# A change to a kernel

A Trainium2 kernel in raw Bass. Each change is traced through the code before it is run; then its result is given, and at the end why.

## The inputs

From the reference program:

~~~python
kernel_name = 'mk_xattn_ffn_d4_seqx_r8_7de162'
~~~

The reference program's inputs, by name, type and shape:

~~~text
x: float32 [16, 64, 256]
ctx_2048: float32 [16, 64, 256]
L0_xattn_w: float32 [256]
L0_xattn_u: float32 [256]
L0_ffn_W_gate: float32 [16, 256]
L0_ffn_W_qkv: float32 [768, 256]
L1_xattn_wq: float32 [256, 256]
L1_xattn_bq: float32 [256]
L1_xattn_wkv: float32 [512, 256]
L1_xattn_bkv: float32 [512]
L1_xattn_wp: float32 [256, 256]
L1_xattn_bp: float32 [256]
L1_ffn_input2: float32 [256, 256]
L1_ffn_scale: float32 []
L1_ffn_scale1: float32 []
L2_ffn_w_gate_up: float32 [2048, 256]
L2_ffn_w_proj: float32 [256, 1024]
L3_ffn_gate_w: float32 [8, 256]
L3_ffn_w1: float32 [8, 896, 256]
L3_ffn_w2: float32 [8, 256, 896]
L3_ffn_w3: float32 [8, 896, 256]
~~~

## The kernel

This version passes the check below. Parts that the changes do not touch are left out, as marked.

~~~python
from contextlib import ExitStack
import concourse.bass as bass
from concourse import mybir
F32 = mybir.dt.float32
BF16 = mybir.dt.bfloat16
I32 = mybir.dt.int32
U32 = mybir.dt.uint32
ALU = mybir.AluOpType
ACT = mybir.ActivationFunctionType
AX = mybir.AxisListType
P = 128
B, T, D = 16, 64, 256
N = B * T
NT = N // P
KC = D // P
H = 16
HD = D // H
HC = P // HD
NEG = -1e38
MASKED = -1e30
MAGIC = 1.5 * 2.0 ** 23
DH = 8
UNITS = N // DH
TU = P // DH
RING = 4
BEHIND = 13
F8_MAX = 448.0
ONES_BF16 = 0x3F803F80
F32_EPS = 2.0 ** -23
H6 = 4 * D
GROUP = 64
# ... lines 32 to 37 stand in the diff
        self.eng, self.sem, self.n = eng, sem, 0
    def link(self, ins):
        self.n = self.n + 1
        ins.then_inc(self.sem, 1)
        self.eng.wait_ge(self.sem, self.n)
def program(nc, x, ctx_2048, ctx_channels, L0_xattn_w, L0_xattn_u, L0_ffn_W_gate, L0_ffn_W_qkv, L1_xattn_wq, L1_xattn_bq,
            L1_xattn_wkv, L1_xattn_bkv, L1_xattn_wp, L1_xattn_bp, L1_ffn_input2, L1_ffn_scale, L1_ffn_scale1,
            L2_ffn_w_gate_up, L2_ffn_w_proj, L3_ffn_gate_w, L3_ffn_experts, out):
    with ExitStack() as ctx:
        def sb(name, shape, dt=F32):
            return ctx.enter_context(nc.sbuf_tensor(name, shape, dt))
        def sem(name):
            return ctx.enter_context(nc.semaphore(name))
        class Signals(dict):
            def __init__(self, stage):
                self.stage = stage
            def __missing__(self, name):
                self[name] = sem(self.stage + name)
                return self[name]
        X = sb("X", [P, NT * D])
        XN = sb("XN", [P, NT * D])
        ident = sb("ident", [P, P])
        identb = sb("identb", [P, P], BF16)
        stats = sb("stats", [P, NT * 6])
        meanvar = sb("meanvar", [P, NT * 2])
        vareps = sb("vareps", [P, NT])
        rstd = sb("rstd", [P, NT])
        half_neg = sb("half_neg", [P, NT])
        WORDS = 8 * 21 * 256
        region = sb("region", [P, WORDS])
        top = [WORDS]
        def carve(*shape, dt=F32, at=None):
# ... lines 70 to 72 left out
            words = n if dt in (F32, I32, U32) else (n + 1) // 2
# ... lines 74 to 76 left out
            assert at >= 0, "the shared region is full"
# ... lines 78 to 88 left out
        def ps(b, lo=0, hi=512):
            return bank[b // 2][:, 512 * (b % 2) + lo:512 * (b % 2) + hi]
# ... lines 91 to 108 left out
        s_xn = sem("norm_ready")
# ... lines 110 to 145 left out
        wide = sb("wide", [P, 22 * D])
# ... lines 147 to 163 left out
        q1 = XN[:, :].bitcast(BF16)
# ... lines 165 to 169 left out
        OALL = [wide[:, N * (2 + j):N * (3 + j)].rearrange("p (q d) -> p q d", d=D) for j in range(2)]
        NUM5 = [wide[:, 4 * N + D * j:4 * N + D * j + D] for j in range(2)]
        DEN5 = [wide[:, 4 * N + 2 * D + D * j:4 * N + 3 * D + D * j] for j in range(2)]
        low5 = top[0]
        n_dram = nc.dram_tensor("channel_maxima", (NT, 3 * TU * KC, P), BF16, kind="Internal").ap()
        o_dram = nc.dram_tensor("channel_values", (NT, 4, P, D), F32, kind="Internal").ap()
        c_dram = nc.dram_tensor("ctx_parts", (5, DH, UNITS, D), BF16, kind="Internal").ap()
        q_dram = nc.dram_tensor("norm_parts", (3, DH, UNITS, D), BF16, kind="Internal").ap()
# ... lines 178 to 184 left out
        def beside(n, dt=F32):
            words = n if dt == F32 else n // 2
            t_at[0] += words
            assert t_at[0] <= low5
# ... lines 189 to 194 left out
        traw = [wide[:, TCH * j:TCH * j + TCH] for j in range(2)]
# ... lines 196 to 203 left out
        H6B = [carve(H6) for _ in range(2)]
        HT6 = [carve(H6) for _ in range(2)]
        h6sq = carve(H6)
        ssq, sinv = carve(NT), carve(NT)
        s_tern = Signals("ternary_")
        top[0] = WORDS - 2 * NT * D
        C1 = carve(NT * D)
        PR7 = [carve(4, D) for _ in range(2)]
        VT7 = [carve(4, T) for _ in range(2)]
        nmax7, sum7 = carve(2, 4), carve(2, 4)
        s_batch = Signals("batch_")
        gwT = wide[:, 5 * P * KC * 4 - KC * E8:5 * P * KC * 4].rearrange("p (c e) -> p c e", c=KC)
        XT8 = wide[:, 0:KC * N].rearrange("p (c t) -> p c t", c=KC)
        at8 = [KC * N]
        def small(*shape, dt=F32):
            n = 1
            for q in shape:
                n *= q
            ap = wide[:, at8[0]:at8[0] + n]
            at8[0] += n
            if dt != F32:
                ap = ap.bitcast(dt)
            return ap.rearrange("p (a b) -> p a b", a=shape[0]) if len(shape) == 2 else ap
        route = {n: small(NT, E8) for n in ("lg", "ex", "pr", "m", "key", "o1", "o2", "p2", "cnt", "tot", "inc", "pos", "sel")}
        rc = {n: small(NT) for n in ("mx", "z", "rz", "m1", "m2", "k", "den", "n", "nt", "end", "base", "posf", "ones")}
        cnt_b = small(NT * E8 // 2).bitcast(BF16)
        before = small(P // 2).bitcast(BF16)
        onesb = small(P // 2).bitcast(BF16)
        before_f = small(P)
        reset = small(E8, NT)
        rev8 = small(E8)
        tile_no = small(SLOTS)
# ... lines 236 to 244 stand in the diff
        yb = [wide[:, 4 * D + D * j:5 * D + D * j] for j in range(2)]
        silu8 = wide[:, 6 * D:6 * D + I8]
# ... lines 247 to 254 stand in the diff
            e.bn_stats(stats[:, 6 * i:6 * i + 6], X[:, D * i:D * i + D])
        def vec_norm(e, ch, s, first=0):
            if s and s != 5:
                e.wait_ge(x_done, NT * s)
            if not s:
                e.wait_ge(s_loaded["x"], 16)
            for i in range(first, NT):
                if s == 5:
                    e.wait_ge(x_done, NT * (s - 1) + i + 1)
                last = e.bn_stats(stats[:, 6 * i:6 * i + 6], X[:, D * i:D * i + D])
            ch.link(last)
            for i in range(NT):
                last = e.bn_aggr(meanvar[:, 2 * i:2 * i + 2], stats[:, 6 * i:6 * i + 6])
            ch.link(last)
            e.tensor_scalar(vareps[:, :], meanvar[:, 1:2 * NT:2], 1e-5, None, ALU.add).then_inc(s_var, 1)
            e.wait_ge(s_rstd, s + 1)
            for i in range(NT):
                e.tensor_scalar(XN[:, D * i:D * i + D], X[:, D * i:D * i + D], meanvar[:, 2 * i:2 * i + 1],
                                rstd[:, i:i + 1], ALU.subtract, ALU.mult).then_inc(s_xn, 1)
        def pool_norm(e, s):
            e.wait_ge(s_var, s + 1)
            e.tensor_tensor(rstd[:, :], vareps[:, :], half_neg[:, :], ALU.pow).then_inc(s_rstd, 1)
        def quantise(e, ch, src, dst, sc):
            ch.link(e.tensor_reduce(sc[:, 0:1], src, AX.X, ALU.max, apply_absolute_value=True))
            ch.link(e.tensor_scalar(sc[:, 1:2], sc[:, 0:1], 1.0 / 127.0, 1e-8, ALU.mult, ALU.max))
            ch.link(e.reciprocal(sc[:, 2:3], sc[:, 1:2]))
            ch.link(e.tensor_scalar(dst, src, sc[:, 2:3], 127.0, ALU.mult, ALU.min))
            ch.link(e.tensor_scalar(dst, dst, -127.0, MAGIC, ALU.max, ALU.add))
            return e.tensor_scalar(dst, dst, MAGIC, sc[:, 1:2], ALU.subtract, ALU.mult)
        def round_f8(e, ch, v, m, out_):
            ch.link(e.tensor_scalar(m.bitcast(U32), v.bitcast(U32), 0x7F800000, None, ALU.bitwise_and))
            ch.link(e.tensor_scalar(m, m, 2.0 ** -6, 1.5 * 2.0 ** 20, ALU.max, ALU.mult))
            ch.link(e.tensor_tensor(v, v, m, ALU.add))
            ch.link(e.tensor_tensor(v, v, m, ALU.subtract))
            ch.link(e.tensor_scalar(m, v, F8_MAX, -F8_MAX, ALU.min, ALU.max))
            ch.link(e.tensor_tensor(m, v, m, ALU.subtract))
            ch.link(e.tensor_scalar(m, m, 3e38, 0.0, ALU.mult, ALU.mult))
            return e.tensor_tensor(out_, v, m, ALU.add)
        def split3(e, ch, src, rest, parts):
            ch.link(e.tensor_copy(parts[0], src))
            ch.link(e.tensor_tensor(rest, src, parts[0], ALU.subtract))
            ch.link(e.tensor_copy(parts[1], rest))
            ch.link(e.tensor_tensor(rest, rest, parts[1], ALU.subtract))
# ... lines 298 to 304 left out
        def pool_attention(e, ch, s):
            def kbd(i):
                if i >= 2:
                    e.wait_ge(s_att["scores_made"], NT * s + i - 1)
                for c in range(1 if s == 0 else KC):
                    src = kTs if s == 0 else KT[:, c, P * i:P * i + P]
                    last = e.tensor_tensor(KBD[i % 2][c], src.unsqueeze(1).broadcast_to([P, HC, P]),
                                           headmask.unsqueeze(2).broadcast_to([P, HC, P]), ALU.mult)
                last.then_inc(s_att["key_blocks"], 1)
            if s == 0:
                for t in range(NT + 1):
# ... lines 316 to 318 left out
                    if t < NT:
# ... lines 320 to 322 left out
                        e.tensor_copy(krep, SEL[:, t, 0:HD].unsqueeze(1).broadcast_to([P, HC, HD])).then_inc(s_att["key_repeated"], 1)
# ... lines 324 to 332 left out
        def pe_attention(e, s, token_to_channel):
# ... lines 334 to 344 left out
            if s == 0:
                token_to_channel(XN, 0, s_xn, NT)
            else:
# ... lines 348 to 361 left out
                token_to_channel(XN, 0, s_att["norm_quantised"], 0)
# ... lines 363 to 444 left out
            if s == 1:
                token_to_channel(XN, 0, s_att["out_quantised"], 0)
# ... lines 447 to 452 left out
        def act_attention(e, ch, s, leave, turned):
# ... lines 454 to 460 left out
            if s == 1:
                leave(QT, 4, s_att["q_in_psum"], s_att["q_ready"], bqcol, base=4)
# ... lines 463 to 516 left out
        def vec_attention(e, ch, s):
            vec_norm(e, ch, s + 1, (0, NT - 1)[s])
            if s == 1:
                e.wait_ge(s_xn, NT * (s + 2))
                amax, scale, inv = (gate[:, j, 0:NT] for j in range(3))
                ch.link(e.tensor_reduce(amax, XN[:, :].rearrange("p (t d) -> p t d", d=D), AX.X, ALU.max,
# ... lines 523 to 525 left out
                for i in range(NT):
                    xi = XN[:, D * i:D * i + D]
                    last = e.tensor_scalar(xi, xi, inv[:, i:i + 1], 127.0, ALU.mult, ALU.min)
                ch.link(last)
                ch.link(e.tensor_scalar(XN[:, :], XN[:, :], -127.0, MAGIC, ALU.max, ALU.add))
                for i in range(NT):
                    xi = XN[:, D * i:D * i + D]
                    e.tensor_scalar(xi, xi, MAGIC, scale[:, i:i + 1], ALU.subtract, ALU.mult)\
                        .then_inc(s_att["norm_quantised"], 1)
                vec_f8_weights(e, ch)
            def select(i):
# ... lines 537 to 544 left out
                e.tensor_reduce(nmx[:, 0:1], lg, AX.X, ALU.max, negate=True).then_inc(s_att["gates_read"], 1)
# ... lines 546 to 548 left out
                ch.link(e.tensor_reduce(gate[:, 5, 1:2], gate[:, 1, :], AX.X, ALU.max))
                ch.link(e.tensor_scalar(gate[:, 2, :], gate[:, 1, :], gate[:, 5, 1:2], None, ALU.is_equal))
                ind = gate[:, 2, :].unsqueeze(2).broadcast_to([P, H, HD])
# ... lines 552 to 558 left out
                ch.link(e.tensor_reduce(SEL[:, i, :].rearrange("p (s d) -> p s d", d=HD),
                                        tmp.rearrange("p (s h d) -> p s d h", h=H, d=HD), AX.X, ALU.add))
                e.tensor_scalar(SEL[:, i, HD:2 * HD], SEL[:, i, HD:2 * HD], gate[:, 5, 2:3], None, ALU.mult).then_inc(s_att["kv_selected"], 1)
            def shift(i):
# ... lines 563 to 566 left out
                ch.link(e.tensor_reduce(gate[:, 6, :], src, AX.X, ALU.max))
                if i >= 2:
                    e.wait_ge(s_att["probs_ready"], NT * s + i - 1)
                e.tensor_tensor(SS[i % 2].rearrange("p (h m) -> p h m", m=T), src,
                                gate[:, 6, :].unsqueeze(2).broadcast_to([P, H, T]), ALU.subtract).then_inc(s_att["scores_shifted"], 1)
# ... lines 572 to 576 left out
            def normalise(i):
                e.wait_ge(s_att["values_made"], NT * s + i + 1)
                o = ps(4 + i % 2, 0, H * (HD + 1)).rearrange("p (h d) -> p h d", d=HD + 1)
                ch.link(e.reciprocal(rec.unsqueeze(2), o[:, :, HD:HD + 1]))
                dst = OA[:, i, :]
                ins = e.tensor_tensor(dst.rearrange("p (h d) -> p h d", d=HD), o[:, :, 0:HD],
                                      rec.unsqueeze(2).broadcast_to([P, H, HD]), ALU.mult)
                ins.then_inc(s_att["out_normalised"], 1)
                e.wait_ge(s_att["out_normalised"], NT * s + i + 1)
                if s == 0:
                    xi = X[:, D * i:D * i + D]
# ... lines 588 to 590 left out
                else:
                    quantise(e, ch, dst, XN[:, D * i:D * i + D], gate[:, 7, 0:4]).then_inc(s_att["out_quantised"], 1)
# ... lines 593 to 599 left out
            if s == 1:
                for i in range(NT):
                    xi = X[:, D * i:D * i + D]
                    if i == 0:
                        for j in range(NT):
                            xj = X[:, D * j:D * j + D]
# ... lines 606 to 611 left out
        def vec_f8(e, ch):
            vec_norm(e, ch, 3, NT - 1)
            e.wait_ge(s_xn, 4 * NT)
            for hf in range(2):
                cols = slice(N * hf, N * hf + N)
                ch.link(e.tensor_scalar(f8a, XN[:, cols], fsc[:, 0:1], None, ALU.mult))
                ch.link(round_f8(e, ch, f8a, f8b, q1[:, cols]))
                e.wait_ge(s_dve, ch.n)
                e.sem_inc(s_f8["norm_rounded"], 1)
            for i in range(NT):
                e.wait_ge(s_f8["projected"], i + 2 - i % 2)
                xi = X[:, D * i:D * i + D]
# ... lines 624 to 679 left out
        def sp_stack_q(e, i):
            e.wait_ge(s_chan[f"norm_parts_stored{i % RING}"], 16 * 3 * (i // RING + 1))
            src = q_dram[:, :, TU * i:TU * i + TU, :].rearrange("j k u d -> (j k) (u d)")
            e.dma_start(QS[i % RING][0:ROWS, :, :].rearrange("p u d -> p (u d)"),
                        src.unsqueeze(0).broadcast_to([3, 3 * DH, TU * D])).then_inc(s_chan[f"stacked{i % RING}"], 16)
            e.dma_start(QS[i % RING][ROWS:ROWS + 3, :, :], fill5[0:3, :].rearrange("p (u d) -> p u d", d=D))\
                .then_inc(s_chan[f"stacked{i % RING}"], 16)
        def sp_channel(e):
            def store(i):
                if i < NT:
                    e.wait_ge(s_chan["norm_split"], i + 1)
                    sp_parts(e, i, q_dram, qpart, s_chan[f"norm_parts_stored{i % RING}"])
# ... lines 692 to 698 left out
            store(0)
            store(1)
            for i in range(RING):
                stack(i)
                store(i + 2)
            for i in range(NT + 2):
# ... lines 705 to 710 left out
                store(i + RING + 2)
# ... lines 712 to 726 left out
        def pool_context_parts(e, ch, h_):
# ... lines 728 to 731 left out
            e.sem_inc(s_chan["ctx_split"], 1)
        def pool_blank_keys(e, ch, i):
            if i == 0:
                e.wait_ge(s_chan["ctx_parts_stored"], 16 * 5 * NT)
            if i < RING:
                ch.link(e.memset(KS[i][64:P, :, :].rearrange("p u d -> p (u d)").bitcast(U32), 0))
            elif i == RING:
                ch.link(e.memset(fill5[0:32, :].bitcast(U32), 0))
            elif i == RING + 1:
                ch.link(e.memset(fill5[32:64, :].bitcast(U32), ONES_BF16))
                e.sem_inc(s_chan["fill_ready"], 1)
        def pool_channel(e, ch):
            e.wait_ge(x_done, 3 * NT)
            e.wait_ge(s_rstd, 4)
            for r in range(RING):
                ch.link(e.memset(QS[r][64:P, :, :].rearrange("p u d -> p (u d)").bitcast(U32), 0))
            e.sem_inc(s_chan["query_blanks"], 1)
            ch.link(e.memset(VT1[:, :, :, DH:2 * DH], 1.0))
            ch.link(e.memset(VT1[:, :, UNITS, 0:DH], 1.0))
            e.sem_inc(s_chan["value_columns"], 1)
# ... lines 752 to 853 left out
        def split_q(e, ch, i, rest):
            e.wait_ge(s_xn, 4 * NT + i + 1)
            cols = slice(D * i, D * i + D)
            split3(e, ch, XN[:, cols], rest, [q[:, cols] for q in qpart]).then_inc(s_chan["norm_split"], 1)
# ... lines 858 to 865 left out
        def add_values(e, ch, i):
            e.wait_ge(s_chan["sums_inverted"], i + 1)
            ch.link(e.tensor_tensor(NUM5[i % 2], NUM5[i % 2], DEN5[i % 2], ALU.mult))
            xi = X[:, D * i:D * i + D]
            e.tensor_tensor(xi, xi, NUM5[i % 2], ALU.add).then_inc(x_done, 1)
        def vec_channel(e, ch):
# ... lines 872 to 877 left out
            def maxima(w):
                i = w // TP5
                for u in range(2):
# ... lines 881 to 885 left out
                    e.tensor_reduce(nmax[i % 2][:, at_:at_ + KC], ps(u).rearrange("p (c n) -> p c n", c=KC), AX.X, ALU.max,
# ... lines 887 to 904 left out
        def later(w, n):
            return not isinstance(w, int) or w >= n
# ... lines 907 to 910 left out
        def spread(ap):
            return ap.unsqueeze(2).broadcast_to([P, TCH // GROUP, GROUP])
# ... lines 913 to 927 left out
        def vec_ternary_weights(e, ch, c):
# ... lines 929 to 935 left out
            ch.link(e.tensor_reduce(tscale[:, g], by_group(w), AX.X, ALU.add, apply_absolute_value=True))
# ... lines 937 to 940 left out
            e.tensor_tensor(by_group(tneg[c % 2]), by_group(w), spread(tlow[:, g]), ALU.is_lt).then_inc(s_tern["weights_signs"], 1)
        def pool_ternary_weights(e, ch, c):
# ... lines 943 to 945 left out
            ch.link(e.tensor_tensor(pos, pos, neg, ALU.subtract))
            ch.link(e.tensor_tensor(by_group(pos), by_group(pos), spread(tscb[:, g]), ALU.mult))
            ch.link(e.tensor_tensor(pos, pos, w, ALU.subtract))
# ... lines 949 to 956 left out
        def vec_ternary(e, ch):
# ... lines 958 to 978 left out
            def add(i):
                e.wait_ge(s_tern["projected"], i + 1)
                e.wait_ge(s_tern["rms_inverted"], i + 1)
                xi = X[:, D * i:D * i + D]
# ... lines 983 to 1025 left out
        def pe_ternary(e, token_to_channel):
# ... lines 1027 to 1035 left out
            token_to_channel(XN, 0, s_xn, 5 * NT)
# ... lines 1037 to 1069 left out
        def pe_batch(e):
            e.wait_ge(s_batch["ctx_masked"], 1)
            e.wait_ge(s_xn, 7 * NT)
            def scores(i):
                if i >= 2:
                    e.wait_ge(s_batch["probs_ready"], i - 1)
                for b in range(2):
                    for ec in range(KC):
                        last = e.matmul(bank[i % 2][:, 512 * b + D * ec:512 * b + D * ec + D],
                                        (C, C1)[b][:, D * i + P * ec:D * i + P * ec + P], XN[:, D * i:D * i + D],
# ... lines 1080 to 1101 left out
        def vec_batch(e, ch):
            vec_norm(e, ch, 6, NT - 1)
            def maxima(i):
                e.wait_ge(s_batch["scores_made"], i + 1)
                if i >= 2:
                    e.wait_ge(s_batch["probs_ready"], i - 1)
                ch.link(e.tensor_reduce(nmax7[:, i % 2, :], bank[i % 2][:, :].rearrange("p (j d) -> p j d", d=D), AX.X,
                                        ALU.max, negate=True))
                e.tensor_scalar(nmax7[:, i % 2, :], nmax7[:, i % 2, :], D ** -0.5, None, ALU.mult).then_inc(s_batch["maxima_ready"], 1)
            def weigh(i):
                e.wait_ge(s_batch["probs_ready"], i + 1)
                if i >= 2:
                    e.wait_ge(s_batch["values_made"], i - 1)
                ch.link(e.reciprocal(sum7[:, i % 2, :], sum7[:, i % 2, :]))
                for b in range(2):
                    for ec in range(KC):
                        j = 2 * b + ec
                        last = e.tensor_scalar(VT7[i % 2][:, j, :], CT[:, ec, P * i + T * b:P * i + T * b + T],
                                               sum7[:, i % 2, j:j + 1], None, ALU.mult)
                last.then_inc(s_batch["values_weighed"], 1)
            def add(i):
                e.wait_ge(s_batch["values_made"], i + 1)
                xi = X[:, D * i:D * i + D]
                e.tensor_tensor(xi, xi, ps(4 + i % 2, 0, D), ALU.add).then_inc(x_done, 1)
                if i >= 1:
                    tile_stats(e, 7, i - 1)
            for t in range(NT + 3):
                for fn, lag in ((weigh, 1), (maxima, 0), (add, 3)):
                    if 0 <= t - lag < NT:
                        fn(t - lag)
        def sp_experts(e):
            e.wait_ge(x_done, 6 * NT)
            e.dma_start(gwT, L3_ffn_gate_w).then_inc(s_moe["router_loaded"], 16)
            for x8 in range(E8):
# ... lines 1136 to 1153 stand in the diff
            last = first + (SLOTS - first) // 2 * 2
            def step(w, par, check):
                for fn, lag in fns:
                    if not check or 0 <= w - lag < SLOTS:
                        fn(w - lag, (par - lag) % 2)
            for w in range(first):
                step(w, w % 2, True)
            with e.Fori(first, last, 2) as w:
                step(w, 0, False)
                step(w + 1, 1, False)
            for w in range(last, SLOTS + most):
# ... lines 1165 to 1172 stand in the diff
            ch.link(e.tensor_copy(before, before_f))
            ch.link(e.memset(onesb, 1.0))
            ch.link(e.memset(reset, 1.0))
            ch.link(e.memset(reset[:, :, 0:1], 0.0))
# ... lines 1177 to 1196 stand in the diff
            wide_e = [P, NT, E8]
            def per_tile(a):
                return a.unsqueeze(2).broadcast_to(wide_e)
# ... lines 1200 to 1206 stand in the diff
            e.wait_ge(s_moe["logits_exp"], 1)
            ch.link(e.tensor_reduce(v["z"], r["ex"], AX.X, ALU.add))
            ch.link(e.reciprocal(v["rz"], v["z"]))
            ch.link(e.tensor_tensor(r["pr"], r["ex"], per_tile(v["rz"]), ALU.mult))
            for src, m, o in (("pr", "m1", "o1"), ("p2", "m2", "o2")):
                ch.link(e.tensor_reduce(v[m], r[src], AX.X, ALU.max))
                ch.link(e.tensor_tensor(r["m"], r[src], per_tile(v[m]), ALU.is_equal))
                ch.link(e.tensor_tensor(r["key"], r["m"], per_expert(rev8), ALU.mult))
                ch.link(e.tensor_reduce(v["k"], r["key"], AX.X, ALU.max))
                ch.link(e.tensor_tensor(r[o], r["key"], per_tile(v["k"]), ALU.is_equal))
                if o == "o1":
                    ch.link(e.scalar_tensor_tensor(r["p2"], r["o1"], -2.0, r["pr"], ALU.mult, ALU.add))
            e.tensor_tensor(cnt_b.rearrange("p (t e) -> p t e", e=E8), r["o1"], r["o2"], ALU.add).then_inc(s_moe["choices_made"], 1)
            ch.link(e.tensor_tensor(v["den"], v["m1"], v["m2"], ALU.add))
            ch.link(e.reciprocal(v["den"], v["den"]))
            e.tensor_tensor(weight8[:, 0, :], v["m1"], v["den"], ALU.mult)
            ch.link(e.tensor_tensor(weight8[:, 1, :], v["m2"], v["den"], ALU.mult))
            e.wait_ge(s_moe["ranks_made"], 1)
            ch.link(e.tensor_copy(r["tot"], ps(6, 64, 128).rearrange("p (t e) -> p e t", e=E8)))
            ch.link(e.tensor_tensor_scan(r["inc"].rearrange("p a b -> p (a b)"), reset.rearrange("p a b -> p (a b)"),
                                         r["tot"].rearrange("p a b -> p (a b)"), 0.0, ALU.mult, ALU.add))
            ch.link(e.tensor_tensor(r["cnt"], r["inc"], r["tot"], ALU.subtract))
            ch.link(e.tensor_scalar(v["nt"], r["inc"][:, :, NT - 1], 1.0 / P, (P - 1) / (2.0 * P), ALU.mult, ALU.add))
            ch.link(e.tensor_scalar(v["nt"], v["nt"], MAGIC, None, ALU.add))
            ch.link(e.tensor_scalar(v["nt"], v["nt"], MAGIC, None, ALU.subtract))
            ch.link(e.tensor_tensor_scan(v["end"], v["ones"], v["nt"], 0.0, ALU.mult, ALU.add))
            ch.link(e.tensor_tensor(v["base"], v["end"], v["nt"], ALU.subtract))
            ch.link(e.tensor_scalar(v["base"], v["base"], float(P), None, ALU.mult))
            ch.link(e.tensor_tensor(r["pos"], ps(6, 0, 64).rearrange("p (t e) -> p t e", e=E8),
                                    r["cnt"].rearrange("p e t -> p t e"), ALU.add))
# ... lines 1237 to 1250 stand in the diff
                for hf in range(2):
                    cols = slice(I8 // 2 * hf, I8 // 2 * (hf + 1))
                    e.wait_ge(s_moe["silu_ready"], 2 * s + hf + 1)
                    e.tensor_tensor(HB8[par][:, cols], silu8[:, cols], bank[hf][:, 512:512 + I8 // 2], ALU.mult)\
                        .then_inc(s_moe["hidden_ready"], 1)
            def hidden_T(s, par):
                e.wait_ge(s_moe["hidden_turned"], s + 1)
                if later(s, 2):
                    e.wait_ge(s_moe["down_made"], s - 1)
                e.tensor_copy(HT8[par][:, 512:I8], bank[2][:, 512:I8]).then_inc(s_moe["hidden_T_vector"], 1)
            def result(s, par):
                e.wait_ge(s_moe["down_made"], s + 1)
                if later(s, 2):
                    e.wait_ge(s_moe[f"results_stored{par}"], 8 * (s - par))
# ... lines 1265 to 1271 stand in the diff
        def act_experts(e, turned):
# ... lines 1273 to 1279 stand in the diff
                    e.wait_ge(s_moe["gate_up_made"], 2 * s - 2)
                e.activation(xbT[par], ps(6, 0, D), ACT.Copy).then_inc(s_moe["rows_T_ready"], 1)
            def gate_silu(s, par):
                for hf in range(2):
                    e.wait_ge(s_moe["gate_up_made"], 2 * s + hf + 1)
                    if later(s, 1):
                        e.wait_ge(s_moe["hidden_ready"], 2 * s + hf - 1)
                    e.activation(silu8[:, I8 // 2 * hf:I8 // 2 * (hf + 1)], bank[hf][:, 0:I8 // 2], ACT.Silu)\
                        .then_inc(s_moe["silu_ready"], 1)
            def hidden_T(s, par):
                e.wait_ge(s_moe["hidden_turned"], s + 1)
                if later(s, 2):
# ... lines 1292 to 1297 stand in the diff
            e.wait_ge(s_moe["router_loaded"], 16)
            for i in range(NT):
                for c in range(KC):
                    last = e.matmul(ps(5, E8 * i, E8 * i + E8), XT8[:, c, P * i:P * i + P], gwT[:, c, :], start=(c == 0),
                                    stop=(c == KC - 1))
            last.then_inc(s_moe["logits_in_psum"], 1)
# ... lines 1304 to 1309 stand in the diff
                e.wait_ge(s_moe[f"rows_in{par}"], 8 * (s - par) + 16)
                if later(s, 1):
                    e.wait_ge(s_moe["rows_T_ready"], s)
                for c in range(KC):
                    last = e.transpose(ps(6, P * c, P * c + P), xb[par][:, P * c:P * c + P], ident[:, :])
                last.then_inc(s_moe["rows_turned"], 1)
            def expert(s):
                return e.value_load(etab[0:1, bass.ds(s, 1)], min_val=0, max_val=(E8 - 1) * ESIZE)
            def gate_up(s, par):
                off = expert(s)
                e.wait_ge(s_moe["rows_T_ready"], s + 1)
                hw = I8 // 2
                for hf in range(2):
                    if later(s, 1):
                        e.wait_ge(s_moe["hidden_ready"], 2 * s + hf - 1)
                    for c in range(KC):
                        for gu in range(2):
                            last = e.matmul(bank[hf][:, 512 * gu:512 * gu + hw], xbT[par][:, P * c:P * c + P],
                                            region[:, bass.ds(off + (2 * gu + c) * I8 + hw * hf, hw)],
                                            start=(c == 0), stop=(c == KC - 1))
                    last.then_inc(s_moe["gate_up_made"], 1)
            def hidden_T(s, par):
                e.wait_ge(s_moe["hidden_ready"], 2 * s + 2)
                if later(s, 1):
                    e.wait_ge(s_moe["hidden_T_scalar"], s)
                    e.wait_ge(s_moe["hidden_T_vector"], s)
                for k in range(I8 // P):
                    last = e.transpose(bank[2][:, P * k:P * k + P], HB8[par][:, P * k:P * k + P], ident[:, :])
                last.then_inc(s_moe["hidden_turned"], 1)
            def down(s, par):
                off = expert(s)
                e.wait_ge(s_moe["hidden_T_scalar"], s + 1)
                e.wait_ge(s_moe["hidden_T_vector"], s + 1)
                if later(s, 1):
                    e.wait_ge(s_moe["results_ready"], s)
                for k in range(I8 // P):
                    last = e.matmul(ps(7, 0, D), HT8[par][:, P * k:P * k + P],
                                    region[:, bass.ds(off + 4 * I8 + D * k, D)], start=(k == 0), stop=(k == I8 // P - 1))
                last.then_inc(s_moe["down_made"], 1)
            slot_steps(e, [(rows_T, 0), (down, 3), (hidden_T, 2), (gate_up, 1)])
        block = ctx.enter_context(nc.Block())
        @block.sync
        def _(e):
            e.dma_start(X[:, :].rearrange("p (t d) -> p t d", d=D),
                        x.rearrange("(t b) s d -> (b s) t d", b=2)).then_inc(s_loaded["x"], 16)
            for dst, src in ((ucol, L0_xattn_u), (wcol, L0_xattn_w), (bqcol, L1_xattn_bq), (bkcol, L1_xattn_bkv[0:D])):
                e.dma_start(dst, src.rearrange("(c p) -> p c", p=P), allow_slow_non_contiguous=True).then_inc(s_loaded["cols"], 16)
            for dst, src in ((bvrow, L1_xattn_bkv[D:2 * D]), (bprow, L1_xattn_bp)):
                e.dma_start(dst, src.partition_broadcast(P)).then_inc(s_loaded["cols"], 16)
            e.dma_start(wq_raw, L1_xattn_wq.rearrange("(r p) d -> p r d", p=P)).then_inc(s_loaded["wqp"], 16)
            e.dma_start(wp_raw, L1_xattn_wp.rearrange("(r p) d -> p r d", p=P)).then_inc(s_loaded["wqp"], 16)
            e.dma_start(C.rearrange("p (t d) -> p t d", d=D),
                        ctx_2048.rearrange("(t b) s d -> (b s) t d", b=2)).then_inc(s_loaded["ctx"], 16)
            e.dma_start(CT, ctx_channels).then_inc(s_loaded["ctxT"], 16)
            e.dma_start(wqkvT, L0_ffn_W_qkv).then_inc(s_loaded["wqkv"], 16)
            e.dma_start(wgT, L0_ffn_W_gate).then_inc(s_loaded["wqkv"], 16)
            e.dma_start(wkvT, L1_xattn_wkv).then_inc(s_loaded["wkv"], 16)
            for i in range(NT // 2):
                sp_context_parts(e, i)
            e.wait_ge(x_done, NT)
            e.dma_start(q2_raw, L1_ffn_input2.rearrange("(c p) d -> p c d", p=P)).then_inc(s_f8["weights_loaded"], 16)
            e.dma_start(fsc[:, 0:1], L1_ffn_scale.unsqueeze(0).partition_broadcast(P)).then_inc(s_f8["weights_loaded"], 16)
            e.dma_start(fsc[:, 1:2], L1_ffn_scale1.unsqueeze(0).partition_broadcast(P)).then_inc(s_f8["weights_loaded"], 16)
            for i in range(NT // 2, NT):
                sp_context_parts(e, i)
# ... lines 1375 to 1380 stand in the diff
                e.dma_start(out_tiles[i], X[:, D * i:D * i + D]).then_inc(s_out, 16)
            e.wait_ge(s_out, 16 * NT)
        @block.gpsimd
        def _(e):
            ch = Chain(e, s_pool)
            e.memset(half_neg[:, :], -0.5)
            ch.link(e.memset(ident[:, :], 0.0))
            ch.link(e.affine_select(out=ident[:, :], in_=ident[:, :], compare_op=ALU.not_equal, fill=1.0, base=0,
                                    pattern=[[-1, P]], channel_multiplier=1))
            e.tensor_copy(identb[:, :], ident[:, :]).then_inc(s_ident, 1)
            e.wait_ge(s_loaded["cols"], 96)
            ch.link(e.tensor_scalar(nucol, ucol, -1.0, None, ALU.mult))
            ch.link(e.tensor_scalar(nwcol, wcol, -1.0, None, ALU.mult))
            for c in range(KC):
                ch.link(e.tensor_copy(DEC[c][:, 0:N], wcol[:, c:c + 1].broadcast_to([P, N])))
                e.memset(DEC[c][:, 0:N:T], NEG).then_inc(s_dec, 1)
            pool_norm(e, 0)
            pool_context_parts(e, ch, 0)
            e.wait_ge(s_loaded["ctxT"], 16)
            for c in range(KC):
                e.wait_ge(s_e1, c + 1)
                ch.link(e.tensor_tensor(EV[c][:, 0:N], E[c][:, 0:N], CT[:, c, :], ALU.mult))
                e.wait_ge(s_scan, c + 1)
                ch.link(e.tensor_tensor(DEN[c][:, 0:N], A[c][:, 0:N], QS_[c][:, 0:N], ALU.mult))
                e.tensor_tensor(DEN[c][:, 0:N], DEN[c][:, 0:N], E[c][:, 0:N], ALU.add).then_inc(s_den, 1)
            e.wait_ge(x_done, 1 * NT)
            ch.link(e.memset(headmask, 1.0))
            ch.link(e.affine_select(out=headmask, in_=headmask, compare_op=ALU.is_ge, fill=0.0, base=0,
                                    pattern=[[-HD, HC]], channel_multiplier=1))
            ch.link(e.affine_select(out=headmask, in_=headmask, compare_op=ALU.is_ge, fill=0.0, base=HD - 1,
                                    pattern=[[HD, HC]], channel_multiplier=-1))
            ch.link(e.iota(revh, [[-1, H]], base=H, channel_multiplier=0, allow_small_or_imprecise_dtypes=True))
            ch.link(e.memset(causal_f, 0.0))
            for b in range(2):
                ch.link(e.affine_select(out=causal_f[T * b:T * b + T, :], in_=causal_f[T * b:T * b + T, :],
                                        compare_op=ALU.is_ge, fill=MASKED, base=0, pattern=[[-1, T]],
                                        channel_multiplier=1))
            ch.link(e.tensor_copy(causal, causal_f.unsqueeze(1).broadcast_to([P, HC, T])))
# ... lines 1419 to 1437 left out
        def _(e):
            e.wait_ge(s_ident, 1)
            def token_to_channel(src, first, ready, base):
                for g in range(2 * KC):
                    c, hf = g % KC, g // KC
                    e.wait_ge(ready, base + 4 * (hf + 1))
# ... lines 1444 to 1448 left out
            token_to_channel(XN, 4, s_xn, 0)
# ... lines 1450 to 1476 left out
        def _(e):
            ch = Chain(e, s_act)
            def turned(dst, first, what):
                leave(dst, first, s_turn, s_turned, base=TURN[what])
            def leave(dst, first, full, done, bias=None, base=0):
                for g in range(2 * KC):
                    c, hf = g % KC, g // KC
                    e.wait_ge(full, base + g + 1)
# ... lines 1485 to 1511 left out
        def _(e):
# ... lines 1513 to 1525 left out
            for c in range(KC):
                ch.link(e.tensor_tensor_scan(O[c][:, 1:N + 1], DEC[c][:, 0:N], XT[:, c, :], NEG, ALU.add, ALU.max))
                ch.link(e.tensor_tensor(G[c][:, 0:N], XT[:, c, :], O[c][:, 0:N], ALU.subtract))
# ... lines 1529 to 1541 left out
            Xv = X[:, :].rearrange("p (t d) -> p t d", d=D)
# ... lines 1543 to 1561 left out
def kernel(**inputs):
# ... lines 1563 to 1571 left out
    inputs["L3_ffn_experts"] = _np.concatenate(
        [_channel_rows(_np.asarray(inputs[n])).reshape(E8, P, -1) for n in ("L3_ffn_w1", "L3_ffn_w3", "L3_ffn_w2")], axis=2)
    arrays, args = {}, []
    for name in _INS:
        a = _np.ascontiguousarray(inputs[name])
        arrays[f"in_{name}_dram"] = a
        args.append(nc.dram_tensor(f"in_{name}_dram", a.shape, _mybir.dt.from_np(a.dtype), kind="ExternalInput").ap())
    args.append(nc.dram_tensor("out_0_dram", (B, T, D), _mybir.dt.float32, kind="ExternalOutput").ap())
# ... lines 1580 to 1582 left out
~~~

## The check

Each version is built for the chip and then run in the instruction-level simulator with its race detector on. The run must end, and the outputs must be finite and agree with the reference within bounds. A version can fail by a data race, a semaphore race, a deadlock, NaN or inf, wrong values, a read of memory that it has not written, or a refusal by the build. The simulator fills memory that was never written with NaN and refuses most reads of bytes that still belong to an earlier tile.

## Change 1, to the kernel above

~~~diff
--- before.py
+++ after.py
@@ -32,6 +32,7 @@
 E8, I8 = 8, 896
 ESIZE = 3 * I8 * D // P
 SLOTS = (2 * N + E8 * (P - 1)) // P
+ROWS8 = 2 * N + P
 STAGES = 8
 class Chain:
     def __init__(self, eng, sem):
@@ -236,9 +237,7 @@
         cmp8 = small(SLOTS, E8)
         etf = small(SLOTS)
         assert at8[0] <= 20 * D - KC * E8
-        zero8 = wide[:, 20 * D:21 * D]
         weight8 = sb("weight8", [P, 2, NT])
-        pos8 = sb("pos8", [P, 2, NT], U32)
         etab = sb("etab", [P, SLOTS], I32)
         xb = [wide[:, D * j:D * j + D] for j in range(2)]
         xbT = [wide[:, 2 * D + D * j:3 * D + D * j] for j in range(2)]
@@ -247,8 +246,18 @@
         HB8 = [wide[:, 6 * D + I8 * (j + 1):6 * D + I8 * (j + 2)] for j in range(2)]
         HT8 = [XN[:, I8 * j:I8 * j + I8] for j in range(2)]
         YG = region[:, 0:2 * NT * D].rearrange("p (k t d) -> p k t d", k=2, t=NT)
-        xs_dram = nc.dram_tensor("slot_rows", (SLOTS * P, D), F32, kind="Internal").ap()
-        ys_dram = nc.dram_tensor("slot_results", (SLOTS * P, D), F32, kind="Internal").ap()
+        lo_hot = wide[:, 0:NT * P].bitcast(BF16).rearrange("p (j l) -> p j l", l=P)
+        hi_hot = small(2 * NT * 2 * SLOTS // 2).bitcast(BF16).rearrange("p (j v s) -> p j v s", v=2, s=SLOTS)
+        lane_no, slot_no, tile_base = small(P), small(SLOTS), small(2 * NT)
+        slot_of, lane_of, posk = small(2, NT), small(2, NT), small(2, NT)
+        lane_1, lane_spare = small(1), small(1)
+        source = small(SLOTS)
+        spare = small(SLOTS)
+        assert at8[0] <= 20 * D - KC * E8
+        to_row = sb("to_row", [P, SLOTS], U32)
+        from_row = sb("from_row", [P, SLOTS], U32)
+        xn_dram = nc.dram_tensor("norm_rows", (N, D), F32, kind="Internal").ap()
+        ys_dram = nc.dram_tensor("choice_results", (ROWS8, D), F32, kind="Internal").ap()
         s_moe = Signals("moe_")
         def tile_stats(e, s, i):
             e.wait_ge(x_done, NT * (s - 1) + i + 1)
@@ -1136,18 +1145,13 @@
                 if x8 == E8 - 2:
                     e.wait_ge(x_done, 7 * NT)
                 e.dma_start(region[:, ESIZE * x8:ESIZE * x8 + ESIZE], L3_ffn_experts[x8]).then_inc(s_moe["experts_loaded"], 16)
-            e.wait_ge(s_moe["constants"], 1)
-            e.dma_start(xs_dram.rearrange("(s p) d -> p s d", p=P), zero8.unsqueeze(1).broadcast_to([P, SLOTS, D]))\
-                .then_inc(s_moe["zeros_stored"], 16)
-            e.wait_ge(s_moe["rows_scattered"], 16 * 2 * NT)
-            def load(s, par):
-                if later(s, 2):
-                    e.wait_ge(s_moe["rows_turned"], s - 1)
-                e.dma_start(xb[par], xs_dram[bass.ds(s * P, P), :]).then_inc(s_moe[f"rows_in{par}"], 16)
-            def store(s, par):
-                e.wait_ge(s_moe["results_ready"], s + 1)
-                e.dma_start(ys_dram[bass.ds(s * P, P), :], yb[par]).then_inc(s_moe[f"results_stored{par}"], 16)
-            slot_steps(e, [(load, 0), (store, 4)])
+        def results_in(e, j):
+            e.wait_ge(s_moe["results_stored0"], 16 * ((SLOTS + 1) // 2))
+            e.wait_ge(s_moe["results_stored1"], 16 * (SLOTS // 2))
+            for k in range(2):
+                e.dma_start(YG[:, k, 2 * j:2 * j + 2, :],
+                            ys_dram[N * k + 2 * P * j:N * k + 2 * P * (j + 1), :].rearrange("(t p) d -> p t d", p=P))\
+                    .then_inc(s_moe[f"results_in{j}"], 16)
         def slot_steps(e, fns):
             most = 4
             first = most + 2 + most % 2
@@ -1165,8 +1169,6 @@
                 step(w, w % 2, True)
         def pool_experts(e, ch):
             pool_norm(e, 6)
-            ch.link(e.memset(zero8, 0.0))
-            e.sem_inc(s_moe["constants"], 1)
             ch.link(e.memset(before_f, 1.0))
             ch.link(e.affine_select(out=before_f, in_=before_f, compare_op=ALU.is_ge, fill=0.0, base=-1,
                                     pattern=[[1, P]], channel_multiplier=-1))
@@ -1177,20 +1179,29 @@
             ch.link(e.memset(rc["ones"], 1.0))
             ch.link(e.iota(rev8, [[-1, E8]], base=E8, channel_multiplier=0, allow_small_or_imprecise_dtypes=True))
             ch.link(e.iota(tile_no, [[1, SLOTS]], base=0, channel_multiplier=0, allow_small_or_imprecise_dtypes=True))
+            ch.link(e.iota(lane_no, [[1, P]], base=0, channel_multiplier=0, allow_small_or_imprecise_dtypes=True))
+            ch.link(e.iota(slot_no, [[1, SLOTS]], base=0, channel_multiplier=0, allow_small_or_imprecise_dtypes=True))
+            ch.link(e.iota(tile_base, [[P, 2 * NT]], base=0, channel_multiplier=0, allow_small_or_imprecise_dtypes=True))
+            ch.link(e.iota(lane_1, [[0, 1]], base=1, channel_multiplier=1, allow_small_or_imprecise_dtypes=True))
+            ch.link(e.iota(lane_spare, [[0, 1]], base=2 * N + 1, channel_multiplier=1, allow_small_or_imprecise_dtypes=True))
             e.sem_inc(s_moe["constants"], 1)
             pool_norm(e, 7)
-            e.wait_ge(s_moe["zeros_stored"], 16)
-            for k in range(2):
-                e.wait_ge(s_moe["slots_known"], k + 1)
-                for i in range(NT):
-                    e.indirect_dma_start(xs_dram, bass.IndirectOffsetOnAxis(ap=pos8[:, k, i:i + 1], axis=0),
-                                         XN[:, D * i:D * i + D], None).then_inc(s_moe["rows_scattered"], 16)
-            e.wait_ge(s_moe["results_stored0"], 16 * ((SLOTS + 1) // 2))
-            e.wait_ge(s_moe["results_stored1"], 16 * (SLOTS // 2))
-            for i in range(NT):
-                for k in range(2):
-                    e.indirect_dma_start(YG[:, k, i, :], None, ys_dram,
-                                         bass.IndirectOffsetOnAxis(ap=pos8[:, k, i:i + 1], axis=0)).then_inc(s_moe[f"results_gathered{i}"], 16)
+            e.wait_ge(s_moe["rows_known"], 1)
+            e.wait_ge(s_moe["norm_stored"], 16)
+            def load(s):
+                if s >= 2:
+                    e.wait_ge(s_moe["rows_turned"], s - 1)
+                e.indirect_dma_start(xb[s % 2], None, xn_dram,
+                                     bass.IndirectOffsetOnAxis(ap=from_row[:, s:s + 1], axis=0)).then_inc(s_moe[f"rows_in{s % 2}"], 16)
+            def store(s):
+                e.wait_ge(s_moe["results_ready"], s + 1)
+                e.indirect_dma_start(ys_dram, bass.IndirectOffsetOnAxis(ap=to_row[:, s:s + 1], axis=0),
+                                     yb[s % 2], None).then_inc(s_moe[f"results_stored{s % 2}"], 16)
+            for w in range(SLOTS + 4):
+                if w < SLOTS:
+                    load(w)
+                if w >= 4:
+                    store(w - 4)
         def vec_experts(e, ch):
             vec_norm(e, ch, 7, NT - 1)
             r, v = route, rc
@@ -1200,7 +1211,7 @@
             def per_expert(a):
                 return a.unsqueeze(1).broadcast_to(wide_e)
             e.wait_ge(s_moe["logits_in_psum"], 1)
-            e.wait_ge(s_moe["constants"], 2)
+            e.wait_ge(s_moe["constants"], 1)
             ch.link(e.tensor_copy(r["lg"], ps(5, 0, NT * E8).rearrange("p (t e) -> p t e", e=E8)))
             ch.link(e.tensor_reduce(v["mx"], r["lg"], AX.X, ALU.max))
             e.tensor_tensor(r["lg"], r["lg"], per_tile(v["mx"]), ALU.subtract).then_inc(s_moe["logits_shifted"], 1)
@@ -1237,14 +1248,31 @@
             ch.link(e.tensor_tensor(r["pos"], r["pos"], per_expert(v["base"]), ALU.add))
             for k, o in enumerate(("o1", "o2")):
                 ch.link(e.tensor_tensor(r["sel"], r["pos"], r[o], ALU.mult))
-                ch.link(e.tensor_reduce(v["posf"], r["sel"], AX.X, ALU.add))
-                ch.link(e.tensor_copy(pos8[:, k, :], v["posf"]))
-                e.sem_inc(s_moe["slots_known"], 1)
+                ch.link(e.tensor_reduce(posk[:, k, :], r["sel"], AX.X, ALU.add))
+            ch.link(e.tensor_scalar(slot_of, posk, 1.0 / P, -(P - 1) / (2.0 * P), ALU.mult, ALU.add))
+            ch.link(e.tensor_scalar(slot_of, slot_of, MAGIC, None, ALU.add))
+            ch.link(e.tensor_scalar(slot_of, slot_of, MAGIC, None, ALU.subtract))
+            ch.link(e.scalar_tensor_tensor(lane_of, slot_of, -float(P), posk, ALU.mult, ALU.add))
+            ch.link(e.tensor_tensor(hi_hot[:, :, 0, :], slot_no.unsqueeze(1).broadcast_to([P, 2 * NT, SLOTS]),
+                                    slot_of.rearrange("p k t -> p (k t)").unsqueeze(2).broadcast_to([P, 2 * NT, SLOTS]), ALU.is_equal))
+            ch.link(e.tensor_tensor(hi_hot[:, :, 1, :], hi_hot[:, :, 0, :],
+                                    tile_base.unsqueeze(2).broadcast_to([P, 2 * NT, SLOTS]), ALU.mult))
+            ch.link(e.tensor_scalar(hi_hot[:, :, 0, :], hi_hot[:, :, 0, :], lane_1, None, ALU.mult))
+            for k in range(2):
+                e.tensor_tensor(lo_hot[:, NT * k:NT * k + NT, :], lane_no.unsqueeze(1).broadcast_to([P, NT, P]),
+                                lane_of[:, k, :].unsqueeze(2).broadcast_to([P, NT, P]), ALU.is_equal).then_inc(s_moe["rows_marked"], 1)
             ch.link(e.tensor_tensor(cmp8, tile_no.unsqueeze(2).broadcast_to([P, SLOTS, E8]),
                                     v["end"].unsqueeze(1).broadcast_to([P, SLOTS, E8]), ALU.is_ge))
             ch.link(e.tensor_reduce(etf, cmp8, AX.X, ALU.add))
             ch.link(e.tensor_scalar(etf, etf, E8 - 1.0, float(ESIZE), ALU.min, ALU.mult))
             e.tensor_copy(etab[:, :], etf).then_inc(s_moe["tile_experts"], 1)
+            e.wait_ge(s_moe["rows_summed"], 1)
+            ch.link(e.tensor_copy(spare, ps(3, SLOTS, 2 * SLOTS)))
+            ch.link(e.scalar_tensor_tensor(source, ps(3, 0, SLOTS), -1.0, spare, ALU.add, ALU.add))
+            ch.link(e.tensor_scalar(spare, source, 0.0, lane_spare, ALU.is_lt, ALU.mult))
+            ch.link(e.tensor_tensor(source, source, spare, ALU.add))
+            ch.link(e.tensor_copy(to_row[:, :], source))
+            e.tensor_scalar(from_row[:, :], to_row[:, :], N - 1, None, ALU.bitwise_and).then_inc(s_moe["rows_known"], 1)
             def hidden(s, par):
                 if later(s, 2):
                     e.wait_ge(s_moe["hidden_turned"], s - 1)
@@ -1265,7 +1293,7 @@
                 e.tensor_copy(yb[par], ps(7, 0, D)).then_inc(s_moe["results_ready"], 1)
             slot_steps(e, [(hidden_T, 2), (result, 3), (hidden, 1)])
             for i in range(NT):
-                e.wait_ge(s_moe[f"results_gathered{i}"], 32)
+                e.wait_ge(s_moe[f"results_in{i // 2}"], 32)
                 xi = X[:, D * i:D * i + D]
                 ch.link(e.scalar_tensor_tensor(xi, YG[:, 0, i, :], weight8[:, 0, i:i + 1], xi, ALU.mult, ALU.add))
                 e.scalar_tensor_tensor(xi, YG[:, 1, i, :], weight8[:, 1, i:i + 1], xi, ALU.mult, ALU.add).then_inc(x_done, 1)
@@ -1273,7 +1301,11 @@
             turned(XT8, 0, "moe")
             e.wait_ge(s_moe["logits_shifted"], 1)
             e.activation(route["ex"], route["lg"], ACT.Exp).then_inc(s_moe["logits_exp"], 1)
+            e.wait_ge(s_xn, 8 * NT)
+            e.dma_start(xn_dram.rearrange("(t p) d -> p t d", p=P), XN[:, :].rearrange("p (t d) -> p t d", d=D))\
+                .then_inc(s_moe["norm_stored"], 16)
             e.wait_ge(s_moe["tile_experts"], 1)
+            e.wait_ge(s_moe["rows_known"], 1)
             def rows_T(s, par):
                 e.wait_ge(s_moe["rows_turned"], s + 1)
                 if later(s, 2):
@@ -1292,6 +1324,8 @@
                     e.wait_ge(s_moe["down_made"], s - 1)
                 e.activation(HT8[par][:, 0:512], bank[2][:, 0:512], ACT.Copy).then_inc(s_moe["hidden_T_scalar"], 1)
             slot_steps(e, [(rows_T, 0), (hidden_T, 2), (gate_silu, 1)])
+            for j in (1, 3):
+                results_in(e, j)
         def pe_experts(e, token_to_channel):
             token_to_channel(XN, 0, s_xn, 7 * NT)
             e.wait_ge(s_turned, TURN["moe"] + 4)
@@ -1304,6 +1338,11 @@
             e.wait_ge(s_moe["choices_made"], 1)
             e.matmul(ps(6, 0, 64), before, cnt_b, start=True, stop=True)
             e.matmul(ps(6, 64, 128), onesb, cnt_b, start=True, stop=True).then_inc(s_moe["ranks_made"], 1)
+            for j in range(2 * NT):
+                e.wait_ge(s_moe["rows_marked"], 1 + j // NT)
+                last = e.matmul(ps(3, 0, 2 * SLOTS), lo_hot[:, j, :], hi_hot[:, j, :, :].rearrange("p v s -> p (v s)"),
+                                start=(j == 0), stop=(j == 2 * NT - 1))
+            last.then_inc(s_moe["rows_summed"], 1)
             e.wait_ge(s_moe["tile_experts"], 1)
             e.wait_ge(s_moe["experts_loaded"], 16 * E8)
             def rows_T(s, par):
@@ -1375,6 +1414,8 @@
             sp_first_keys(e)
             sp_channel(e)
             sp_experts(e)
+            for j in (0, 2):
+                results_in(e, j)
             out_tiles = out.rearrange("(t b) s d -> t (b s) d", b=2)
             for i in range(NT):
                 e.wait_ge(x_done, NT * (STAGES - 1) + i + 1)
~~~

### Trace

Step 1. Hunks in order.
- ROWS8 = 2·1024+128 = 2176; SLOTS = 3064//128 = 23.
- zero8 and pos8 go; xs_dram goes; ys_dram becomes choice_results (2176 rows); xn_dram, to_row and from_row are added, with lo_hot at wide[0:1024], hi_hot and small tiles.
- SP loses the zero store, row loads and result stores; results_in(e, j) is added.
- Pool loses the zero memset and one constants increment, gains five iotas, and takes over loads and stores as indirect DMAs.
- Vector waits constants 1, builds slot_of, lane_of, hi_hot, lo_hot, then decodes ps(3) into to_row and from_row.
- ACT stores XN to xn_dram, waits rows_known, ends with results_in 1 and 3; SP does 0 and 2.
- PE adds 16 matmuls into ps(3).

Step 2. Space in wide. at8 starts at 2048; route 832 gives 2880, rc 104 gives 2984, cnt_b, before and onesb give 3144, before_f 3272, reset 3336, rev8 3344, tile_no 3367, cmp8 3551, etf 3574. hi_hot 368 words reaches 3942; lane_no 4070, slot_no 4093, tile_base 4109, slot_of, lane_of and posk 4157, two scalars 4159, source and spare 4205. The limit is 5104, so the assert holds. lo_hot is 1024 words = 2048 bf16 = 16·128. The shapes agree.

Step 3. Are the new constants written while wide still serves an earlier stage? Pool writes them after pool_norm(e, 6), whose s_var count 7 follows vec_norm(6) waiting x_done 48. The ternary stage is finished by then. The printed batch lines use C, C1, CT, XN and the carved PR7 and VT7; OALL and NUM5 belong to the channel stage. CT's placement is left out, but OALL occupies wide[2048:4096] and traw the front, so a context tensor kept there would not survive to the batch stage. Vector's `wait_ge(s_moe["constants"], 1)` follows the sole sem_inc, after all chained iotas.

Step 4. Arithmetic. before is strict (column − row − 1 ≥ 0), so pos counts from 0. For pos = 128s+l, slot_of rounds s + l/128 − 127/256, between s−0.497 and s+0.497, to s; lane_of = pos − 128·slot_of = l. Hot v=1 is computed from the unscaled v=0 as 128j, at most 1920 = 15·128, exact in bf16. Then v=0 becomes p+1, at most 128, also exact. Each (slot, lane) gets at most one contribution, in fp32 PSUM. source = (p+1) − 1 + 128j, with j = 8k+t, giving 1024k+128t+p.

Step 5. Empty lanes: source = −1, spare = 2049+l, the sum 2048+l, last 2175, in bounds of ROWS8. from_row is to_row & 1023: for k=1 it gives the token, for an empty lane row l. Every fetched row exists in xn_dram, so no NaN enters. The AND reads U32 after the chained copy into to_row; integer masks on U32 match raw-bit operation.

Step 6. lo_hot overwrites XT8's first half. Vector has waited logits_in_psum, so the router matmuls have read XT8. rows_marked is incremented by the two lo_hot writes; hi_hot's last write is chained before them. PE waits 1 for j=0..7 and 2 for j=8..15. The last matmul's increment gives rows_summed, in program order on PE.

Step 7. PSUM: ps(3) is bank[1][:, 512:558], 46 columns, one bank, start only at j=0. The next user is gate_up hf=1, gu=1. It waits rows_T_ready, ACT waits rows_known, and Vector has read ps(3) by then. Earlier users are batch scores; x_done 7·NT lies behind the router, and token_to_channel is closed by s_turned. Vector's scalar_tensor_tensor has only one PSUM tensor input because spare was copied to SBUF first.

Step 8. Do silu8 (1536..2432), HB8 (2432..4224), xb (0..512) or xbT (512..1024) clobber live small tiles or hot tiles? Pool's load waits rows_known, ACT waits rows_known, and Vector's hidden waits silu_ready. rows_known comes from the last read of source's results and implies rows_summed, so hi_hot and lo_hot are dead. etab, weight8, to_row and from_row have their own tensors.

Step 9. XN: ACT waits s_xn 64 before storing to xn_dram; the DMA reads XN while HT8 later overwrites it. Pool waits norm_stored 16 before the first load, PE waits rows_in, and HT8 follows from PE. Ordered, and the same wait covers the gather's read of xn_dram.

Step 10. Pipeline counts. load(0) and load(1) are free; load(2) waits rows_turned 1; PE wants rows_in0 of 16 then 32. load(22) waits 21. store(0) is issued at w=4 after load(4), which needs rows_T(2). Result(2) wants results_stored0 of 16, i.e. store(0), needing only result(0). load(w) depends on PE step w−2 and store(w−5), whose down is PE step w−2. No cycle. Final counts are 12·16 = 192 and 11·16 = 176, as results_in waits.

Step 11. results_in reads ys rows 1024k+256j.. in "(t p)" order, matching step 4; all 2048 are written once. YG overwrites expert 0's weights, but all results are stored, so PE is done. Each results_in{j} takes two DMAs and Vector waits the full 32.

Step 12. Are the stores mutually ordered? store(s) and store(s+1) use opposite parity; store(s+1) waits only results_ready s+2, and result(s+1) waited only for store(s−1). If both slots hold an empty lane l, both write row 2048+l. With about 20 slots used, slots 20..22 would be wholly empty and write all 128 spare rows. The Trainium skill's DMA page says two DMAs on one queue are not ordered in their writes. So DRAM rows 2048..2175 can be written by two DMAs in flight. The rows are never read, so no value depends on it. Within one DMA the rows are distinct. Whether the detector resolves runtime indices is not printed. The old code scattered sixteen unordered DMAs into xs_dram, so it evidently does not count an indirect DMA as touching the whole tensor against its queue neighbours; that does not settle the repeated-row case.

Step 13. Weighing: values, counts, space and banks close. The one open place is the write-write overlap on the spare rows, possible as a race report but harmless in data. The riskiest new access with a consequence is xb over lo_hot, closed by Pool's `e.wait_ge(s_moe["rows_known"], 1)`. A pass is forecast, with a data race on the spare rows as the alternative.

Verdict before the run: it passes the check (chance of passing: 66 in 100).

### Result

The version failed with a data race.

~~~text
RaceCondition: Single-core race (core 0)
WRITE(choice_results) without proper synchronization with prior op WRITE(choice_results) that updates moe_results_stored1 to 144, but this WRITE only waited on moe_results_stored1 >= 128. Both are SDMA packets (numbered per (queue, engine) ring, over the whole run, in the order their producers registered them): prior is packet #39 on SWDGE queue 0 (qPoolDynamic) engine 10; current is packet #41 on SWDGE queue 0 (qPoolDynamic) engine 10: same ring (engine 10), but no packet from #39 up to (not including) #41 carries DMB or WB, and a bit on the later packet itself orders nothing before it. Remed [cut]
Prior Instruction I-871 :  PL DMACopy out=[dt.float32@choice_results_set:[[256, 2176], [1, 256]]] in=[dt.float32@wide_set+1280:[[5632, 128], [1, 256]], dt.uint32@to_row_set+17:[[23, 128], [1, 1]], R[Pool_last_index_869]] queue=qPoolDynamic mode=Copy oob_is_err=True cce_op=AluOpType.bypass single_packet=False ant_dge_precooked=False  update:S[moe_results_stored1]+=16
Current Instruction I-879 :  PL DMACopy out=[dt.float32@choice_results_set:[[256, 2176], [1, 256]]] in=[dt.float32@wide_set+1024:[[5632, 128], [1, 256]], dt.uint32@to_row_set+18:[[23, 128], [1, 1]], R[Pool_last_index_877]] queue=qPoolDynamic mode=Copy oob_is_err=True cce_op=AluOpType.bypass single_packet=False ant_dge_precooked=False  update:S[moe_results_stored0]+=16
~~~

## Trying a fix

Step 12 found it: I-871 is store(17) and I-879 store(18), both scattering empty lanes to spare rows of choice_results. Store(18) knows only moe_results_stored1 >= 128, not 144. A repair must make each store wait for the one before it. The message is cut after "Remed".

~~~diff
--- before.py
+++ after.py
@@ -1196,4 +1196,6 @@
             def store(s):
                 e.wait_ge(s_moe["results_ready"], s + 1)
+                if s >= 1:
+                    e.wait_ge(s_moe[f"results_stored{(s - 1) % 2}"], 16 * ((s + 1) // 2))
                 e.indirect_dma_start(ys_dram, bass.IndirectOffsetOnAxis(ap=to_row[:, s:s + 1], axis=0),
                                      yb[s % 2], None).then_inc(s_moe[f"results_stored{s % 2}"], 16)
~~~

For s = 18 the new wait is moe_results_stored1 >= 144, exactly store(17); s = 1 asks moe_results_stored0 for 16. By induction all earlier stores have landed, so every repeated spare row is ordered. The awaited DMA is already issued and waits on nothing, so no deadlock arises, and the final counts stay 192 and 176. The remaining risk is a fault after store 18, in results_in or the weighing, which the race hid; the trace found none. Chance of passing: 88 in 100.

The patched version passed the check.

The run confirms that ordering neighbouring stores removes the race and deadlocks nothing; the patched version was not run on a chip. The patch cures the fault with more order than needed. Full slots wait too, so no two neighbouring stores overlap even where they share no row, and Pool issues no later load while it waits. "A repair must make each store wait" is false: spare rows distinct per slot, through `lane_spare` and `ROWS8`, would need no wait.

## Why change 1 failed

The deciding rule is on the Trainium skill's DMA page: sharing an engine and queue does not order two DMAs' writes. Waiting for the earlier one's full completion count does.

Before the change no two unordered stores named the same row. The zeros written to every row of `xs_dram` had landed before the scatters, by Pool's `e.wait_ge(s_moe["zeros_stored"], 16)`. SP stored each slot to its own rows, `ys_dram[bass.ds(s * P, P), :]`, and Pool's scatters into `xs_dram` went to distinct positions.

On a chip the overlap would do no harm (not run): `results_in` reads only rows 0 to 2047, so the order in which the spare rows land reaches no output. Only the checker objects.

The trace in hindsight. Step 12 found the overlap, then step 13 discounted it: "possible as a race report but harmless in data". The check fails on unordered accesses whether or not the bytes are read later, so harmlessness was no ground for a pass.

Step 12 also left open "Whether the detector resolves runtime indices". Its own evidence pointed one way. The removed code issued sixteen scatters into `xs_dram` with no wait for one another's completion and passed, which fits a detector that compares the rows actually named. Equal rows would then be reported.

The printed code already made equal rows possible: `lane_spare` is `small(1)`, one value per lane and none per slot, while alternate parity leaves neighbouring stores unordered.

The message names slots 17 and 18. The "slots 20..22" of step 12 rested on an assumed count of used slots; its clause "If both slots hold an empty lane l" is the general condition and covers partly filled slots too. The counts recounted in steps 2, 4, 5 and 10 hold, and the patched version passed with them unchanged.

To carry over. When padding lanes of several indirect stores are sent to dump rows, check that every two stores that can be in flight together name different rows, or order them by a completion wait. Under this race check, rows that nobody reads still count.
